# A change to a kernel

A Trainium2 kernel in raw Bass. Each change is traced through the code before it is run; then its result is given, and at the end why.

## The inputs

From the reference program:

~~~python
kernel_name = 'mk_flamingo_gated_d2_seqx_r8_112fb4'
~~~

The reference program's inputs, by name, type and shape:

~~~text
x: float32 [64, 64, 128]
ctx_1024: float32 [64, 64, 128]
g_xattn: float32 [2]
g_ffn: float32 [2]
L0_xattn_wq: float32 [128, 128]
L0_xattn_wk: float32 [128, 128]
L0_xattn_wv: float32 [128, 128]
L0_xattn_wo_w: float32 [128, 128]
L0_xattn_wo_b: float32 [128]
L0_ffn_gate_w: float32 [64, 128]
L0_ffn_gate_bias: float32 [64]
L0_ffn_Wg: float32 [64, 88, 128]
L0_ffn_Wu: float32 [64, 88, 128]
L0_ffn_Wd: float32 [64, 128, 88]
L0_ffn_Sg: float32 [176, 128]
L0_ffn_Su: float32 [176, 128]
L0_ffn_Sd: float32 [128, 176]
L1_xattn_W_q: float32 [128, 128]
L1_xattn_b_q: float32 [128]
L1_xattn_W_k: float32 [128, 128]
L1_xattn_b_k: float32 [128]
L1_xattn_W_v: float32 [128, 128]
L1_xattn_b_v: float32 [128]
L1_xattn_W_o: float32 [128, 128]
L1_xattn_b_o: float32 [128]
L1_ffn_Wg: float32 [128, 8]
L1_ffn_W1: float32 [8, 128, 512]
L1_ffn_b1: float32 [8, 512]
L1_ffn_W2: float32 [8, 512, 128]
L1_ffn_b2: float32 [8, 128]
~~~

## The kernel

This version passes the check below. Parts that the changes do not touch are left out, as marked.

~~~python
import numpy as np
from contextlib import ExitStack
import concourse.bass as bass
from concourse import mybir
ALU = mybir.AluOpType
ACT = mybir.ActivationFunctionType
AX = mybir.AxisListType
F32 = mybir.dt.float32
F32R = mybir.dt.float32r
BF16 = mybir.dt.bfloat16
I32 = mybir.dt.int32
U32 = mybir.dt.uint32
P = 128
BATCH, SEQ, D = 64, 64, 128
TOK = BATCH * SEQ
HEADS, HD = 16, 8
EPS = 1e-5
MASKED = -1e30
GB = 4
GTOK = GB * SEQ
GROUPS = TOK // GTOK
LAGS = 6
STEPS = GROUPS + LAGS - 1
FULL = GROUPS + 2
STRIPS = 4
VW = HD + 1
E0, I0, TOPG0 = 64, 88, 4
RSCALE = 2.5
WROW = 2 * I0 + P
TILES = TOK // P
TOPK0 = 8
HALVES = 2
HGROUPS = GROUPS // HALVES
# ... lines 34 to 41 stand in the diff
SHB = TILES // 2
HRTB = BLOCKS // NB
RTB = HALVES * HRTB
NBT = SHB + RTB
XR = 3
YR = 2
SHIFT_AT = HRTB + 4
PIECES = 4
SOONER = 11
EARLY_GROUPS = SOONER // 2
LATE_RING = 7
COMBINE_AT = [HRTB + 7 + t * 11 // 3 for t in range(SOONER)]
FILL_GATHERS = (7, 7, 8)
TABLES_AT = (6, 18)
LATER = 5
FIRST_SHIFT = 12
EARLY = 5
E1, F1 = 8, 512
SHARED = 176
ROUTED0 = E0 * I0
CHUNKS = ((ROUTED0 + SHARED) // P + 1, E1 * F1 // P)
CW = (3 * P, 2 * P)
PERIOD = 11 * P
TOPK1 = 2
FC = F1 // P
ROW1 = P + E1
W1C, W2C, W2B, W1E, W1ROW = F1 + FC, F1 + FC, 2 * F1 + FC, 2 * F1 + FC + P, 2 * F1 + FC + ROW1
BLOCKS1 = TOK // HALVES * TOPK1 // P + E1
HROWS1 = E1 * CAP + E1 * P
ROWS1 = HALVES * HROWS1
BATCHES1 = BLOCKS1 // NB
RT1 = HALVES * BATCHES1
NBLOCKS1 = HALVES * BLOCKS1
WRING = 4
FTILES = 4
LATE_Y = (1, 6)
PARTS = ((0, 2), (2, 8), (8, 16), (16, 24), (24, 32))
C_ID, C_JM, C_HM, C_COS, C_SIN, C_BAND, C_TRI, C_END = 0, 128, 130, 134, 198, 262, 326, 390
B_LE, B_LT, B_BASE, B_ROW, B_AT, B_OFF, B_SHIFT, B_END = 0, 128, 192, 320, 512, 896, 1024, 1152
K_BASE, K_AT, K_OFF, K_NUM, K_BACK, K_NONE, K_ONE, K_END = 0, 16, 96, 112, 114, 146, 154, 218
K_FILE = K_END + E1 * ROW1
def constants():
# ... lines 84 to 88 left out
    half = D // 2
# ... lines 90 to 100 left out
def spread_rows():
# ... lines 102 to 106 left out
    for h in range(HALVES):
        b[0, B_BASE + h * E0:B_BASE + (h + 1) * E0] = e * (CAP - P)
        b[1, B_BASE + h * E0:B_BASE + (h + 1) * E0] = e * P
        b[2, B_BASE + h * E0:B_BASE + (h + 1) * E0] = h * E0 * (CAP - P)
        b[3, B_BASE + h * E0:B_BASE + (h + 1) * E0] = h * (HROWS - E0 * (CAP - P))
        b[:, B_AT + h * BLOCKS:B_AT + (h + 1) * BLOCKS] = np.arange(BLOCKS) + h * HROWS // P
        b[:, B_OFF + h * E0:B_OFF + (h + 1) * E0] = (e * CAP + h * HROWS) * D
        b[:, B_SHIFT + h * E0:B_SHIFT + (h + 1) * E0] = h * BLOCKS * P - (e * CAP + h * HROWS)
    b[:, B_ROW:B_AT] = np.arange(BLOCKS)
    k = np.zeros((P, K_FILE), np.float32)
    e = np.arange(E1)
    for h in range(HALVES):
        mine = slice(h * E1, (h + 1) * E1)
        k[0, K_BASE:K_AT][mine] = e * (CAP - P)
        k[1, K_BASE:K_AT][mine] = e * P
        k[2, K_BASE:K_AT][mine] = h * E1 * (CAP - P)
        k[3, K_BASE:K_AT][mine] = h * (HROWS1 - E1 * (CAP - P))
        k[4, K_BASE:K_AT][mine] = -1
        k[:, K_AT + h * BLOCKS1:K_AT + (h + 1) * BLOCKS1] = np.arange(BLOCKS1) + h * HROWS1 // P
        k[:, K_OFF:K_NUM][:, mine] = (e * CAP + h * HROWS1) * ROW1
# ... lines 127 to 131 left out
    pads[:, :, D:] = (TOK * TOPK1 + (E1 + e) * P + row[:, None])[:, :, None]
    return b, k
def build(nc, A, out):
    x_dram = A["x"].rearrange("b s d -> (b s) d").rearrange("(t p) d -> p t d", p=P)
    out_dram = out.rearrange("b s d -> (b s) d").rearrange("(t p) d -> p t d", p=P)
    with ExitStack() as ctx:
# ... lines 138 to 141 left out
        bank = [ctx.enter_context(nc.psum_tensor(f"bank{i}", [P, 512], F32)) for i in range(8)]
        score = bank[0:4]
        w0, w1, w2, w3 = bank[4:8]
        xs = nc.dram_tensor("expert_rows", (ROWS, D), I32).ap()
        flat = xs.rearrange("r d -> (r d)")
        ys = nc.dram_tensor("expert_results", (HALVES * BLOCKS * P, D), I32).ap()
        xs1 = nc.dram_tensor("expert_rows1", (ROWS1, ROW1), I32).ap()
        flat1 = xs1.rearrange("r d -> (r d)")
        ys1 = nc.dram_tensor("expert_results1", (TOK * TOPK1 + 2 * E1 * P, D), I32).ap()
        x = sb("x", [P, TOK])
        xn2T = sb("xn2T", [P, TILES, ROW1])
        xn2all = xn2T[:, :, 0:D]
# ... lines 154 to 157 left out
        blk = sb("blk", [P, B_END])
        lei = sb("lei", [P, P], BF16)
        ones = sb("ones", [P, P], BF16)
        base = sb("base", [P, HALVES, E0], BF16)
        total = sb("total", [P, HALVES, E0], BF16)
        one = sb("one", [P, 2])
        zero = sb("zero", [P, ROW1])
# ... lines 165 to 180 left out
        yg1 = late_rows[:].rearrange("p u t k d -> p (u t k d)").rearrange("p (t k d) -> p t k d", k=TOPK1, d=D)
# ... lines 182 to 188 left out
        nblk = sb("nblk", [P, 4, HALVES])
        wtot = sb("wtot", [P, TILES])
        gates = sb("gates", [P, 4])
        tabT = sb("tails", [1, HALVES * E0], I32)
        nblkP = sb("nblkP", [E0, HALVES, P])
        shift_row = sb("shift_row", [P, HALVES, E0])
        blk1 = sb("blk1", [P, K_END])
        base1 = sb("base1", [P, HALVES, E1], BF16)
        total1 = sb("total1", [P, HALVES, E1], BF16)
# ... lines 198 to 203 left out
        nblk1 = sb("nblk1", [P, 4, HALVES])
        ends1 = sb("ends1", [E1, HALVES, BLOCKS1])
        tabs1 = sb("tabs1", [1, 2 * E1 + 2 * NBLOCKS1], I32)
        tabT1 = tabs1[:, 0:HALVES * E1]
# ... lines 208 to 246 left out
        tabs = sb("tabs", [P, 1024], I32)
        junk = sb("junk", [P, 2, TOPK0, E0])
        tabW, tabR = tabs[0:1, 0:HALVES * BLOCKS], tabs[0:1, 512:512 + HALVES * BLOCKS]
# ... lines 250 to 271 left out
        s_wexp, s_pad = sem("experts_loaded"), sem("pads_zeroed")
        s_tail, s_scat = [[sem(f"{n}{h}") for h in range(HALVES)] for n in ("tails_zeroed", "rows_scattered")]
# ... lines 274 to 288 left out
        s_cnt, s_nb, s_tab = sem("blocks_summed"), sem("blocks_known"), sem("tables")
# ... lines 290 to 299 left out
        def layer_semaphores(L):
            names = (
# ... lines 302 to 304 left out
                "at", "at_copied", "y", "resid", "stats2", "varp2", "rstd2", "neg2", "xn2", "x2t", "x2t_copied",
# ... lines 306 to 318 left out
        def table_part(n):
            return [(h, n - TABLES_AT[h]) for h in range(HALVES) if 0 <= n - TABLES_AT[h] < 4]
        def has_group(j):
            return [0 <= j - lag < GROUPS for lag in range(LAGS)]
        def registers(eng, table, at, n, top):
            _, values = nc.values_load_multi_w_load_instructions(
                table[:, at:at + n], engines=(eng.engine,), min_val=0, max_val=top,
                skip_runtime_bounds_check_because="the table holds clamped block numbers")
            return values
# ... lines 328 to 330 left out
        STORED = [[((h * HRTB - u + YR - 1) // YR) * 16 for u in range(YR)] for h in range(1, HALVES + 1)]
        GATHERED = [(HTILES // 4 + rounds(u)) * TOPK0 * 16 for u in range(YR)]
        SCATTERED = [[GATHERED[u] + ((h * BATCHES1 - u + YR - 1) // YR) * NB * 16 for u in range(YR)] for h in range(1, HALVES + 1)]
# ... lines 334 to 336 left out
        def _(sp):
# ... lines 338 to 355 left out
                    sp.dma_start(bcol[:, 2:3], A["L1_bv"].rearrange("(n a) -> n a", a=1)).then_inc(S["others"], 16)
                    sp.dma_start(bcol[:, 0:1], A["L1_bq"].rearrange("(n a) -> n a", a=1)).then_inc(S["others"], 16)
                    sp.dma_start(bcol[:, 1:2], A["L1_bk"].rearrange("(n a) -> n a", a=1)).then_inc(S["others"], 16)
            def load_x(part):
                t, end = PARTS[part]
                sp.dma_start(x[:, t * P:end * P].rearrange("p (t d) -> p t d", d=P), x_dram[:, t:end, :]).then_inc(s_x[part], 16)
            mixed = A["mix0"].rearrange("p (c w) -> p c w", w=CW[0])
            def load_piece(e, c, times, q, r, n):
                experts, chunks = slice(e, e + 16 * (times - 1) + 1, 16), slice(c, c + 11 * (times - 1) + 1, 11)
                for half in range(2):
                    sp.dma_start(wexp[:, experts, half * I0 + q:half * I0 + q + n], mixed[:, chunks, half * P + r:half * P + r + n]).then_inc(s_wexp, 16)
                sp.dma_start(wexp[q:q + n, experts, 2 * I0:WROW], mixed[r:r + n, chunks, 2 * P:3 * P]).then_inc(s_wexp, 16)
            def load_experts():
                starts = sorted(set(range(0, PERIOD, I0)) | set(range(0, PERIOD, P)))
                for n, (i, k) in enumerate(zip(starts, starts[1:] + [PERIOD])):
                    sp.wait_ge(layers[0]["vp"], n // 3 + 1)
                    load_piece(i // I0, i // P, 5 if k <= SHARED else 4, i % I0, i % P, k - i)
            def load_mixture():
                mixed1 = A["mix1"].rearrange("p (e c a n) -> p e c a n", e=E1, c=FC, a=2)
                for e in range(E1):
                    sp.wait_ge(layers[1]["vp"], e + 1)
                    for a, at in ((0, 0), (1, W2C)):
                        sp.dma_start(wx[:, e, at:at + F1].rearrange("p (c n) -> p c n", c=FC), mixed1[:, e, :, a, :]).then_inc(s_ffw, 16)
                sp.dma_start(wx[:, :, W1E:W1ROW], A["sel1"][:, K_ONE:K_END].rearrange("p (e n) -> p e n", e=E1)).then_inc(s_ffw, 16)
                sp.dma_start(wx[:, :, F1:F1 + FC], A["b1"].rearrange("p (e c) -> p e c", e=E1)).then_inc(s_ffw, 16)
                for e in range(E1):
                    sp.dma_start(wx[:, e, W2B:W1E], A["L1_ffn_b2"][e:e + 1, :].to_broadcast([P, P])).then_inc(s_ffw, 16)
            def zero_late_tails(h):
                sp.wait_ge(l_tab, (1, 4)[h])
                for e in range(0, E1, 4):
                    for at in registers(sp, tabT1, h * E1 + e, 4, (ROWS1 - E1 * P - P) * ROW1):
                        sp.dma_start(flat1[bass.ds(at, P * ROW1)].rearrange("(p d) -> p d", d=ROW1), zero[:].bitcast(I32)).then_inc(s_tail[h], 16)
            def load_late_rows(m):
                if m == 0:
                    sp.wait_ge(s_comb, TILES * TOPK0)
                if m >= XR:
                    sp.wait_ge(l_xt, m - XR + 1)
                    sp.wait_ge(s_norm, 4 * HALVES + 3 * (m - XR + 1))
                rows[m] = registers(sp, tabR1, m * NB, NB, (ROWS1 - P) * ROW1)
# ... lines 395 to 401 stand in the diff
                if m >= XR:
                    sp.wait_ge(b_xt, SHB + m - XR + 1)
                rows[m] = registers(sp, tabR, m * NB, NB, (ROWS - P) * D)
                for b in range(NB):
                    sp.dma_start(xg[:, m % XR, b, :].bitcast(I32), flat[bass.ds(rows[m][b], P * D)].rearrange("(p d) -> p d", d=D)).then_inc(s_load[m % XR], 16)
            def load_results(h):
                for u in range(YR):
                    sp.wait_ge(s_gath[u], SCATTERED[h][u])
                for q in range(HTILES // FTILES):
                    t = h * HTILES + q * FTILES
                    if h:
                        sp.wait_ge(l_comb, (q + 1) * FTILES * TOPK1)
                    sp.dma_start(yg1[:, q * FTILES:(q + 1) * FTILES, :, :].bitcast(I32),
                                 ys1[t * P * TOPK1:(t + FTILES) * P * TOPK1, :].rearrange("(t p k) d -> p t k d", p=P, k=TOPK1)).then_inc(results_back(q)[0], 16)
            def store_out(h):
                for t in range(h * HTILES, (h + 1) * HTILES, FTILES):
                    sp.wait_ge(l_comb, (t + FTILES) * TOPK1)
                    sp.dma_start(out_dram[:, t:t + FTILES, :],
                                 x[:, t * P:(t + FTILES) * P].rearrange("p (t d) -> p t d", d=P)).then_inc(s_out, 16)
            load_x(0)
            sp.dma_start(cst[:], A["cst"]).then_inc(s_const, 16)
            first_weights(0, layers[0])
            sp.dma_start(blk[:], A["sel0"]).then_inc(s_spread, 16)
            sp.dma_start(blk1[:], A["sel1"][:, 0:K_END]).then_inc(s_spread, 16)
            load_x(1)
            small(0, layers[0])
            for part in range(2, len(PARTS)):
                load_x(part)
# ... lines 430 to 445 stand in the diff
            sp.wait_ge(layers[0]["qp"], GROUPS)
            sp.wait_ge(s_tab, 3)
            for m in range(RTB):
                if m == HRTB:
                    sp.wait_ge(s_tail[1], E0 * 16)
                    sp.wait_ge(s_scat[1], HTILES * TOPK0 * 16)
                    sp.wait_ge(s_tab, 6)
                load_rows(m)
                if m == 4:
                    sp.wait_ge(s_tab, 4)
                if 4 <= m < 4 + E0 // 8:
                    for e in (0, 4):
                        zero_tails(E0 + (m - 4) * 8 + e, 4)
                if m == HRTB // 2:
                    sp.wait_ge(s_slot, GROUPS * 2)
                    first_weights(1, layers[1])
                    small(1, layers[1])
            load_mixture()
            for h in range(HALVES):
                zero_late_tails(h)
                sp.wait_ge(l_tab, (3, 6)[h])
                sp.wait_ge(s_tail[h], (E0 + E1) * 16)
                sp.wait_ge(s_scat[h], HTILES * (TOPK0 + TOPK1) * 16)
                for m in range(h * BATCHES1, (h + 1) * BATCHES1):
                    load_late_rows(m)
                    if m == BATCHES1 + 5:
                        load_results(0)
            store_out(0)
            load_results(1)
            store_out(1)
            sp.wait_ge(s_out, TILES // FTILES * 16)
        N_FIRST, N_OTHERS = 3 * 16, 6 * 16
        N_MIX = (2 * E1 + 2 + E1) * 16
        N_EXP = 26 * 3 * 16
        @block.tensor
        def _(pe):
            ident = cst[:, C_ID:C_ID + P]
            def attention(L):
                S = layers[L]
                pe.wait_ge(s_setup, 5)
                pe.wait_ge(S["weights"], (L + 1) * N_FIRST)
                if L:
                    pe.wait_ge(S["others"], N_OTHERS)
                    pe.matmul(w2[:, 384:512], bcol[:, 2:3].to_broadcast([P, P]), wo[:], start=True, stop=True).then_inc(s_once, 1)
# ... lines 490 to 492 left out
                def step(j, f, m, v, b, r, k, piece=""):
# ... lines 494 to 528 left out
                    def values(u):
# ... lines 530 to 534 left out
                        for pair in range(4):
                            h = u * 4 + pair % 2 * 2
                            at = pair // 2 * 8 * VW + (u % 2 * 4 + pair % 2 * 2) * VW
                            for b2 in range(2):
                                mm = pe.matmul(w2[b2 * SEQ:(b2 + 1) * SEQ, at:at + 2 * VW],
# ... lines 540 to 572 left out
                    def back_attn():
# ... lines 574 to 581 left out
                        mm.then_inc(S["at"], 1)
# ... lines 583 to 623 left out
                        if piece == "out": back_out()
                        if piece == "turn": back_turn()
                        if piece == "logits": back_logits()
                        if piece == "rank": rank_rows()
                        return
                    if v: turn(0)
                    if r: back_turn()
                    if m: scores()
                    if r: back_logits()
                    if f: project_v()
                    if v: values(0); turn(1)
                    if b: back_attn()
                    if m: shift(0)
                    if f: turn_x()
                    if b: back_out()
                    if v: values(1); turn(2)
                    if m: shift(1)
                    if f: project_k()
                    if v: values(2); turn(3)
                    if m: shift(2)
                    if f: project_q()
                    if k: rank_rows()
                    if v: values(3)
                    if m: shift(3)
                slots(step, FULL)
                return step
            def late_tables(h, part, w):
                if part == 0:
                    pe.wait_ge(l_cum, (h + 1) * HGROUPS)
                    return pe.matmul(w[0:E1, 0:1], total1[:, h, :], ones[:, 0:1], start=True, stop=True, skip_group_check=True)
                if part == 1:
                    pe.wait_ge(l_nb, h * 5 + 4)
                    return pe.matmul(w[0:E1, 1:2], blk[0:E1, B_LE:B_LE + E1], nblk1[0:E1, 2, h:h + 1], start=True, stop=True, skip_group_check=True)
                pe.wait_ge(l_nb, h * 5 + 5)
                pe.matmul(w[0:1, 192:192 + BLOCKS1], one[0:E1, 0:1], ends1[:, h, :], start=True, stop=True, skip_group_check=True)
                return pe.matmul(w[0:1, 256:256 + BLOCKS1], nblk1[0:E1, 3, h:h + 1], ends1[:, h, :], start=True, stop=True, skip_group_check=True)
            def block_tables(h, part):
                mine = slice(h * BLOCKS, (h + 1) * BLOCKS)
                if part == 0:
# ... lines 663 to 673 stand in the diff
                    mm = pe.matmul(w2[0:1, mine], nblk[0:E0, 3, h:h + 1], work2[0:E0, 0, mine], start=True, stop=True, skip_group_check=True)
                mm.then_inc(s_cnt, 1)
            def experts(step):
                S = layers[0]
                pe.wait_ge(s_wexp, N_EXP)
                pe.wait_ge(S["probs"], GROUPS * 4)
                pe.wait_ge(S["pt_copied"], GROUPS * 4)
                pe.wait_ge(S["o_done"], GROUPS * 2)
                ident = cst[:, C_ID:C_ID + P]
                offsets = {}
                def turn_rows(n):
                    m = n - SHB
                    if m >= 0:
                        pe.wait_ge(s_load[m % XR], (m // XR + 1) * NB * 16)
                    if n > 1:
                        pe.wait_ge(b_xtc, n - 1)
                    for b in range(NB if m >= 0 else 2):
                        mm = pe.transpose(bank[n % 2][:, b * P:(b + 1) * P], xg[:, m % XR, b, :] if m >= 0 else xn2all[:, 2 * n + b, :], ident)
                    mm.then_inc(b_xt, 1)
                def gate_up(n):
                    m = n - SHB
                    pe.wait_ge(b_xtc, n + 1)
                    if m in (0, HRTB):
                        pe.wait_ge(s_tab, (2, 5)[m // HRTB])
                    if m >= 0:
                        offsets[m] = registers(pe, tabW, m * NB, NB, (E0 - 1) * WROW)
                    if n == SHB + 1:
                        pe.wait_ge(s_key, GROUPS)
                        pe.wait_ge(b_yc, SHB - 1)
                    for h in range(2):
                        if 0 < n <= SHB:
                            pe.wait_ge(b_h, 2 * (n - 1) + h + 1)
                        elif n > SHB + 1:
                            pe.wait_ge(b_h, 2 * (n - 2) + h + 1)
                        out = bank[(2 + 2 * (n % 2) if m >= 0 else 2) + h]
                        if m < 0:
                            mm = pe.matmul(out[:, 0:4 * I0], xgT[:, n % 2, h, :], wexp[:, E0:E0 + 2, 0:2 * I0], start=True, stop=True)
                        else:
                            for b in range(2):
                                mm = pe.matmul(out[:, b * 2 * I0:(b + 1) * 2 * I0], xgT[:, n % 2, 2 * h + b, :],
                                               wflat[:, bass.ds(offsets[m][2 * h + b], 2 * I0)], start=True, stop=True, skip_group_check=True)
                        mm.then_inc(b_gu, 1)
# ... lines 716 to 722 stand in the diff
                        mm = pe.transpose(bank[6][0:I0, b * P:(b + 1) * P], hm[:, n % 2, b, :], ident)
                    mm.then_inc(b_ht, 1)
                def down(n):
                    m = n - SHB
                    pe.wait_ge(b_htc, n + 1)
                    if n:
                        pe.wait_ge(b_yc, n)
                    if n == SHB - 1:
                        pe.wait_ge(S["lg_read"], GROUPS)
                    for b in range(NB):
                        if m < 0:
                            mm = pe.matmul(bank[4 if n < SHB - 1 else 7][:, b // 2 * P:(b // 2 + 1) * P], hT[0:I0, n % 2, b, :],
                                           wexp[0:I0, E0 + b % 2, 2 * I0:WROW], start=b % 2 == 0, stop=b % 2 == 1, skip_group_check=True)
                        else:
                            mm = pe.matmul(bank[7][:, b * P:(b + 1) * P], hT[0:I0, n % 2, b, :],
                                           wflat[0:I0, bass.ds(offsets[m][b] + 2 * I0, P)], start=True, stop=True, skip_group_check=True)
                    mm.then_inc(b_y, 1)
                turn_rows(0)
                gate_up(0)
                turn_rows(1)
                for n in range(NBT + 1):
                    if n + 1 < NBT: gate_up(n + 1)
                    if n + 2 < NBT: turn_rows(n + 2)
                    if n < NBT: turn_hidden(n)
                    if n: down(n - 1)
                    for h, part in table_part(n):
                        pe.wait_ge(b_htc, n + 1)
                        block_tables(h, part)
                    if n == 0: step(FULL, *has_group(FULL), "attn"); step(FULL, *has_group(FULL), "turn")
                    if n == 1: step(FULL, *has_group(FULL), "out"); step(FULL, *has_group(FULL), "logits")
                    if n == 3: step(FULL, *has_group(FULL), "rank")
                    if n == 5: step(FULL + 1, *has_group(FULL + 1), "turn"); step(FULL + 1, *has_group(FULL + 1), "rank")
                    if n == 6: step(FULL + 1, *has_group(FULL + 1), "logits")
                    if n == 10: step(FULL + 2, *has_group(FULL + 2), "rank")
            def late_experts(step):
                S = layers[1]
                pe.wait_ge(s_ffw, N_MIX)
                pe.wait_ge(l_tab, 3)
                pe.wait_ge(S["probs"], GROUPS * 4)
# ... lines 762 to 765 left out
                def turn_rows(m):
# ... lines 767 to 769 left out
                    for b in range(NB):
                        mm = pe.transpose(bank[0][:, b * P:(b + 1) * P], xg1[:, m % XR, b, 0:D], ident)
                    mm.then_inc(l_xt, 1)
                def up(i):
                    m = i // NB
                    if i % NB == 0:
                        pe.wait_ge(l_xtc, m + 1)
                        offsets[m] = registers(pe, tabW1, m * NB, NB, (E1 - 1) * W1ROW)
# ... lines 778 to 817 left out
        def _(act):
            def attention(L):
# ... lines 820 to 830 left out
                def step(j, f, m, v, b, r, k, piece=""):
# ... lines 832 to 855 left out
                    def copy_attn():
                        act.wait_ge(S["at"], B + 1)
# ... lines 858 to 934 left out
            def experts(step):
# ... lines 936 to 952 left out
                def store_rows(m):
                    act.wait_ge(b_yc, SHB + m + 1)
                    act.dma_start(ys[m * NB * P:(m + 1) * NB * P, :].rearrange("(b p) d -> p b d", p=P), yb[:, m % YR, :, :].bitcast(I32)).then_inc(s_store[m % YR], 16)
# ... lines 956 to 998 left out
        def _(dve):
# ... lines 1000 to 1007 left out
            dve.memset(zero[:, 0:D], 0.0)
            def constants_spread():
                dve.wait_ge(s_spread, 32)
                dve.tensor_copy(lei[:], blk[:, B_LE:B_LE + P]).then_inc(s_setup, 1)
                dve.tensor_copy(zero[:, D:ROW1], blk1[:, K_NONE:K_ONE]).then_inc(s_setup, 1)
                dve.tensor_copy(base1[:].rearrange("p h e -> p (h e)"), blk1[:, K_BASE:K_AT])
                dve.tensor_copy(base[:].rearrange("p h e -> p (h e)"), blk[:, B_BASE:B_ROW]).then_inc(s_setup, 1)
            dve.tensor_copy(vm[:].rearrange("p a b h x -> p (a b h) x")[:, :, HD].rearrange("p (n t) -> p n t", t=2),
                            cst[:, C_JM:C_JM + 2].unsqueeze(1).to_broadcast([P, 3 * GB * HEADS // 2, 2]))
            def attention(L):
                S = layers[L]
                E = (E0, E1)[L]
                def split_row():
                    at = L * 9
                    for i in range(3):
                        dve.wait_ge(s_row, at + 2 * i + 1)
                        a = dve.tensor_copy(row_part[:, i, :], row_f[:])
                        a.then_inc(s_row, 1)
                        if i < 2:
                            dve.wait_ge(s_row, at + 2 * i + 2)
                            a = dve.tensor_tensor(row_f[:], row_f[:], row_part[:, i, :], ALU.subtract)
                            a.then_inc(s_row, 1)
                    dve.wait_ge(s_row, at + 6)
                    dve.tensor_scalar(row_sum[:], row_part[:, 0, :], cst[:, C_ID:C_ID + 1], None, ALU.mult).then_inc(s_row, 1)
                    for i in (1, 2):
                        dve.wait_ge(s_row, at + 6 + i)
                        dve.scalar_tensor_tensor(row_sum[:], row_part[:, i, :], cst[:, C_ID + i:C_ID + i + 1], row_sum[:], ALU.mult, ALU.add).then_inc(s_row, 1)
                if L:
                    dve.wait_ge(S["others"], N_OTHERS)
                    dve.wait_ge(s_once, 2)
                    dve.tensor_tensor(row_f[:], w2[:, 384:512], brow[:, 0, :], ALU.add).then_inc(s_row, 1)
                dve.tensor_scalar(bk4[:], cst[:, C_HM:C_HM + 4], bcol[:, 1:2] if L else 0.0, None, ALU.mult).then_inc(S["prep"], 1)
# ... lines 1040 to 1048 left out
                def part_neg(part):
                    dve.wait_ge(S["rstd"], part * 2 + 2)
                    tiles = slice(*PARTS[part])
                    dve.scalar_tensor_tensor(nm[:, tiles], mv[:, tiles, 0], -1.0, rs[:, tiles], ALU.mult, ALU.mult).then_inc(S["neg"], 1)
                def part_stats(part):
                    norm_stats(part, PARTS[part][0], PARTS[part][1] - PARTS[part][0])
                def step(j, f, m, v, b, r, k, piece=""):
# ... lines 1056 to 1060 left out
                    def outs(q):
                        dve.wait_ge(S["op"], V * 4 + q * 2 + 2)
                        o = w2[:, 0:16 * VW].rearrange("p (t h x) -> p t h x", t=2, x=VW)
                        dve.reciprocal(rden[:], o[:, :, :, HD]).then_inc(S["rden"], 1)
                        dve.wait_ge(S["rden"], V * 2 + q + 1)
                        dve.tensor_tensor(on[:, V % 2, :, 64 * q:64 * q + 64].rearrange("p t (h d) -> p t h d", d=HD),
                                          o[:, :, :, 0:HD], rden[:].unsqueeze(3).to_broadcast([P, 2, 8, HD]),
                                          ALU.mult).then_inc(S["o_done"], 1)
                    def rotate(n, ready, read, added, out):
                        dve.wait_ge(ready, F + 1)
                        for h in range(2):
                            a = dve.tensor_tensor(rope[:, 2 * n + h, :].rearrange("p (b s) -> p b s", s=SEQ),
                                                  w0[:, h * GTOK:(h + 1) * GTOK].rearrange("p (b s) -> p b s", s=SEQ),
                                                  cst[:, C_COS + 64 * h:C_COS + 64 * h + 64].unsqueeze(1).to_broadcast([P, GB, 64]),
                                                  ALU.mult)
# ... lines 1076 to 1083 left out
                    def residual():
                        if L == 0 and B == 0:
                            dve.wait_ge(s_once, 1)
                            dve.tensor_scalar(gscale[:], gates[:, 2:3], RSCALE, None, ALU.mult)
                        dve.wait_ge(S["y"], B + 1)
                        xt = x[:, B * GTOK:(B + 1) * GTOK]
                        dve.scalar_tensor_tensor(xt, w1[:, 0:GTOK], gates[:, L:L + 1], xt, ALU.mult, ALU.add).then_inc(S["resid"], 1)
# ... lines 1091 to 1098 left out
                    def norm2_neg():
# ... lines 1100 to 1102 left out
                        dve.scalar_tensor_tensor(nm2[:], mv2[:, :, 0], -1.0, rs2[:], ALU.mult, ALU.mult).then_inc(S["neg2"], 1)
# ... lines 1104 to 1130 left out
                    def ranks(n):
# ... lines 1132 to 1141 left out
                        elif n == 1:
                            a = dve.scalar_tensor_tensor(e.rearrange("p (t n) -> p t n", t=2), d.rearrange("p (t n) -> p t n", t=2), 0.0,
                                                         cst[:, C_TRI:C_END].unsqueeze(1).to_broadcast([P, 2, 64]), ALU.is_equal, ALU.mult)
# ... lines 1145 to 1149 left out
                    def keep_groups():
                        dve.wait_ge(S["route"], R * 5 + 5)
                        dve.scalar_tensor_tensor(masked[:].rearrange("p (g e) -> p g e", e=8), rank[:].unsqueeze(2).to_broadcast([P, 16, 8]),
                                                 float(TOPG0), choice[:].rearrange("p (g e) -> p g e", e=8), ALU.is_lt, ALU.mult).then_inc(S["chain"], 1)
# ... lines 1154 to 1163 left out
                    def pick_three():
# ... lines 1165 to 1169 left out
                        dve.scalar_tensor_tensor(wst[:, R * 2:R * 2 + 2, :].rearrange("p t e -> p (t e)"), rest[:], MASKED * 0.5, sc[:],
                                                 ALU.is_lt, ALU.mult)
                    def count_rows():
# ... lines 1173 to 1177 left out
                        with nc.allow_low_precision(reason="each sum is a whole number of at most 16"):
# ... lines 1179 to 1182 left out
                    def choose(n):
# ... lines 1184 to 1188 left out
                        if n == 0:
# ... lines 1190 to 1193 left out
                            dve.tensor_tensor(xn2T[:, R * 2:R * 2 + 2, D:ROW1], ranked,
                                              blk1[:, K_BACK + R * 2:K_BACK + R * 2 + 2].unsqueeze(2).to_broadcast([P, 2, E1]), ALU.add)
                            dve.tensor_scalar(masks1[:, R % 4, 0:2, :], ranked, float(TOPK1), None, ALU.is_lt).then_inc(l_mask, 1)
                            a = dve.tensor_tensor(one_hot, ranked.unsqueeze(2).to_broadcast([P, 2, TOPK1, E1]),
                                                  blk1[:, K_NUM:K_BACK].unsqueeze(1).unsqueeze(3).to_broadcast([P, 2, TOPK1, E1]), ALU.is_equal)
                        elif n == 1:
                            dve.wait_ge(S["a2v"], R + 1)
                            a = dve.tensor_tensor(parts, one_hot, sc[:, 0:2 * E1].rearrange("p (t e) -> p t e", e=E1).unsqueeze(2).to_broadcast([P, 2, TOPK1, E1]),
                                                  ALU.mult)
# ... lines 1203 to 1208 left out
                        else:
                            a = dve.scalar_tensor_tensor(weights, weights, gates[:, 3:4], wsum[:].unsqueeze(2).to_broadcast([P, 2, TOPK1]), ALU.mult, ALU.mult)
                        a.then_inc(S["chain"], 1)
                    def count_late_rows():
# ... lines 1213 to 1217 left out
                        with nc.allow_low_precision(reason="each sum is a whole number of at most 16"):
# ... lines 1219 to 1222 left out
                    def slot_late_rows(n):
                        spots = picked[:, 2:4, :, :]
                        if n == 0:
                            dve.wait_ge(l_rank, K + 1)
                            if K % HGROUPS == HGROUPS - 1:
                                tails = slice(K // HGROUPS * E1, (K // HGROUPS + 1) * E1)
                                dve.scalar_tensor_tensor(tabT1[:, tails], w1[0:1, 0:E1], float(ROW1), blk1[0:1, K_OFF + tails.start:K_OFF + tails.stop],
                                                         ALU.mult, ALU.add).then_inc(l_tab, 1)
                            if K:
                                dve.wait_ge(l_slot, K * 2)
                            dve.tensor_tensor(spots, chosen[:, K * 2:K * 2 + 2, :, :],
                                              w1[:, 384:384 + 2 * E1].rearrange("p (t e) -> p t e", e=E1).unsqueeze(2).to_broadcast([P, 2, TOPK1, E1]),
                                              ALU.mult).then_inc(l_place, 1)
# ... lines 1236 to 1242 left out
                    def key_rows():
                        dve.wait_ge(s_rank, K + 1)
                        if K % HGROUPS == HGROUPS - 1:
                            tails = slice(K // HGROUPS * E0, (K // HGROUPS + 1) * E0)
                            dve.scalar_tensor_tensor(tabT[:, tails], w1[0:1, 0:E0], float(D), blk[0:1, B_OFF + tails.start:B_OFF + tails.stop],
                                                     ALU.mult, ALU.add).then_inc(s_tab, 1)
                        dve.tensor_tensor(key[:, K * 2:K * 2 + 2, :], w1[:, 384:512].rearrange("p (t e) -> p t e", e=E0),
                                          masks[:, K % 4, 0:2, :], ALU.mult).then_inc(s_key, 1)
# ... lines 1251 to 1313 left out
                        if b: residual()
                        if m: max_rows(3)
                        if b: norm2_neg()
                        if r: choose(0); count_late_rows()
                        if f: bias_queries()
                        if r: choose(1); choose(2)
                        if k: slot_late_rows(0)
                        if r: choose(3)
                        if v: outs(1)
                        if k: slot_late_rows(1)
                        if r: choose(4); choose(5)
                        if EARLY_GROUPS <= j + 1 < GROUPS: late_neg(j + 1)
                        for t in range(SOONER + 1, TILES):
                            if combined_at(t) == j: combine(t)
                if L == 0:
                    part_stats(0)
                    part_neg(0)
                    part_stats(1)
                    constants_spread()
                    part_neg(1)
                slots(step, FULL)
                return step
            def late_tables(h, part, w):
                at = h * 5
                if part == 0:
                    n = [nblk1[0:E1, i, h:h + 1] for i in range(4)]
                    dve.tensor_scalar(n[0], w[0:E1, 0:1], P / 2 - 0.5, 1.0 / P, ALU.add, ALU.mult).then_inc(l_nb, 1)
                    dve.wait_ge(l_nb, at + 1)
                    dve.tensor_scalar(n[1], n[0], ROUND, None, ALU.add).then_inc(l_nb, 1)
                    dve.wait_ge(l_nb, at + 2)
                    dve.tensor_scalar(n[2], n[1], -ROUND, None, ALU.add).then_inc(l_nb, 1)
                    dve.wait_ge(l_nb, at + 3)
                    dve.tensor_scalar(n[3], n[2], -float(P * ROW1), float(CAP * ROW1), ALU.mult, ALU.add).then_inc(l_nb, 1)
                elif part == 1:
                    dve.tensor_scalar(ends1[:, h, :], blk[0:E1, B_ROW:B_ROW + BLOCKS1], w[0:E1, 1:2], None, ALU.is_ge).then_inc(l_nb, 1)
                else:
                    mine = slice(h * BLOCKS1, (h + 1) * BLOCKS1)
                    dve.tensor_scalar(tabW1[:, mine], w[0:1, 192:192 + BLOCKS1], float(E1 - 1), float(W1ROW), ALU.min, ALU.mult).then_inc(l_tab, 1)
                    dve.scalar_tensor_tensor(tabR1[:, mine], blk1[0:1, K_AT + mine.start:K_AT + mine.stop], float(P * ROW1), w[0:1, 256:256 + BLOCKS1],
# ... lines 1353 to 1359 stand in the diff
                    dve.wait_ge(s_nb, at + 1)
                    dve.tensor_scalar(nblk[0:E0, 1, one_half], nblk[0:E0, 0, one_half], ROUND, None, ALU.add).then_inc(s_nb, 1)
                    dve.wait_ge(s_nb, at + 2)
                    dve.tensor_scalar(nblk[0:E0, 2, one_half], nblk[0:E0, 1, one_half], -ROUND, None, ALU.add).then_inc(s_nb, 1)
                    dve.wait_ge(s_nb, at + 3)
                    dve.tensor_copy(nblkP[:, h, :], nblk[0:E0, 2, one_half].to_broadcast([E0, P])).then_inc(s_nb, 1)
                    dve.tensor_scalar(nblk[0:E0, 3, one_half], nblk[0:E0, 2, one_half], -float(P * D), float(CAP * D), ALU.mult, ALU.add).then_inc(s_nb, 1)
                elif part == 1:
                    dve.scalar_tensor_tensor(shift_row[:, h, :], w2[:, 128 + h * E0:128 + (h + 1) * E0], float(P), blk[:, B_SHIFT + ours.start:B_SHIFT + ours.stop],
                                             ALU.mult, ALU.add).then_inc(s_shift, 1)
                    dve.tensor_scalar(work2[0:E0, 0, mine], blk[0:E0, B_ROW:B_AT], w2[0:E0, 4 + h:5 + h], None, ALU.is_ge).then_inc(s_nb, 1)
# ... lines 1371 to 1377 stand in the diff
                        dve.wait_ge(b_act, 2 * n + h + 1)
                        if h == 0 and n > 1:
                            dve.wait_ge(b_ht, n - 1)
                        dve.tensor_tensor(hm[:, n % 2, 2 * h:2 * h + 2, :], hs[:, n % 2, 2 * h:2 * h + 2, :],
                                          bank[(2 + 2 * (n % 2) if n >= SHB else 2) + h][:, 0:4 * I0].rearrange("p (b g i) -> p b g i", b=2, g=2)[:, :, 1, :],
                                          ALU.mult).then_inc(b_h, 1)
                def copy_hidden(n):
                    dve.wait_ge(b_ht, n + 1)
                    if n > 1:
                        dve.wait_ge(b_y, n - 1)
                    dve.tensor_copy(hT[0:I0, n % 2, :, :].rearrange("p b n -> p (b n)"), bank[6][0:I0, :]).then_inc(b_htc, 1)
                def add_shared(n):
                    dve.wait_ge(b_y, n + 1)
                    xt = x[:, n * 2 * P:(n + 1) * 2 * P]
                    dve.scalar_tensor_tensor(xt, bank[4 if n < SHB - 1 else 7][:, 0:2 * P], gates[:, 2:3], xt, ALU.mult, ALU.add).then_inc(b_yc, 1)
                def shift_keys(h, part):
                    tiles = slice(h * HTILES, (h + 1) * HTILES)
                    mine, moved = key[:, tiles, :], work2[:].rearrange("p a n -> p (a n)").rearrange("p (t e) -> p t e", e=E0)
                    at = 1 + h * 5
                    if part == 0:
                        dve.wait_ge(s_shift, at)
                        dve.scalar_tensor_tensor(moved, mine, 0.0, shift_row[:, h, :].unsqueeze(1).to_broadcast([P, HTILES, E0]),
                                                 ALU.is_gt, ALU.mult).then_inc(s_shift, 1)
                        dve.wait_ge(s_shift, at + 1)
                        dve.tensor_tensor(moved, moved, mine, ALU.add).then_inc(s_shift, 1)
                    elif part < 3:
                        dve.wait_ge(s_shift, at + 2)
                        for t in range((part - 1) * HTILES // 2, part * HTILES // 2):
                            a = dve.max(top8y[:, t, :], moved[:, t, :])
                        if part == 2:
                            a.then_inc(s_shift, 1)
                    else:
                        dve.wait_ge(s_shift, at + 3)
                        dve.wait_ge(s_scat[h], HTILES * TOPK0 * 16)
                        dve.tensor_scalar(slot[:, tiles, :], top8y[:], -1.0, None, ALU.add).then_inc(s_shift, 1)
                def pick_weights(t):
                    found = junk[:, t % 2, :, :]
                    if t > 1:
                        dve.wait_ge(s_wk, (t - 1) * 3)
# ... lines 1417 to 1419 left out
                    dve.tensor_tensor(found, found, wst[:, t, :].unsqueeze(1).to_broadcast([P, TOPK0, E0]), ALU.mult).then_inc(s_wk, 1)
                    dve.wait_ge(s_wk, t * 3 + 2)
                    dve.tensor_reduce(wk[:, t, :], found, AX.X, ALU.add).then_inc(s_wk, 1)
                def scale_weights(h):
                    tiles = slice(h * HTILES, (h + 1) * HTILES)
                    sums, mine = wtot[:, tiles], wk[:, tiles, :]
                    dve.wait_ge(s_wk, (h + 1) * HTILES * 3)
                    dve.tensor_reduce(sums, mine, AX.X, ALU.add).then_inc(s_norm, 1)
# ... lines 1428 to 1432 left out
                    dve.scalar_tensor_tensor(mine, mine, gscale[:, 0:1], sums.unsqueeze(2).to_broadcast([P, HTILES, TOPK0]),
                                             ALU.mult, ALU.mult).then_inc(s_norm, 1)
# ... lines 1435 to 1483 left out
            def late_neg(g):
# ... lines 1485 to 1487 left out
                dve.scalar_tensor_tensor(nm[:, tiles], mv[:, tiles, 0], -1.0, rs[:, tiles], ALU.mult, ALU.mult).then_inc(S["neg"], 1)
# ... lines 1489 to 1491 left out
            def combine_part(t, part):
# ... lines 1493 to 1497 left out
                for k in range(part * 2, part * 2 + 2):
                    if k:
                        dve.wait_ge(s_comb, t * TOPK0 + k)
                    dve.scalar_tensor_tensor(xt, rows[:, k, :], wk[:, t, k:k + 1], xt, ALU.mult, ALU.add).then_inc(s_comb, 1)
            def late_experts(step):
                offsets = {}
                def copy_weights(i):
# ... lines 1505 to 1509 left out
                    if b == 0:
                        offsets[m] = registers(dve, tabW1, m * NB, NB, (E1 - 1) * W1ROW)
# ... lines 1512 to 1521 left out
                def find_back(m):
                    own = picked[:, 8:10, :, :].rearrange("p t k e -> p (t k) e")
                    done = 4 * HALVES + 3 * m
# ... lines 1525 to 1527 left out
                    for b in range(NB):
                        a = dve.tensor_tensor(own[:, b, :], xg1[:, m % XR, b, D:ROW1], wxflat[:, bass.ds(offsets[m][b] + W1E, E1)], ALU.mult)
# ... lines 1530 to 1534 left out
                def combine(t):
# ... lines 1536 to 1539 left out
                    for k in range(TOPK1):
                        if k:
                            dve.wait_ge(l_comb, t * TOPK1 + k)
                        dve.scalar_tensor_tensor(xt, yg1[:, t % HTILES, k, :], wk1[:, t, k:k + 1], xt, ALU.mult, ALU.add).then_inc(l_comb, 1)
# ... lines 1544 to 1570 left out
        def _(pool):
            def scatter(i):
# ... lines 1573 to 1575 left out
                pool.indirect_dma_start(xs, bass.IndirectOffsetOnAxis(ap=slot[:, t, k:k + 1], axis=0),
                                        xn2all[:, t, :].bitcast(I32), None).then_inc(s_scat[g // HGROUPS], 16)
            def gather(i):
# ... lines 1579 to 1593 left out
                pool.indirect_dma_start(rows[:, k, :].bitcast(I32), None, ys,
                                        bass.IndirectOffsetOnAxis(ap=slot[:, t, k:k + 1], axis=0)).then_inc(ready, 16)
            def scatter_late(i):
# ... lines 1597 to 1599 left out
                pool.indirect_dma_start(xs1, bass.IndirectOffsetOnAxis(ap=slot1[:, t, k:k + 1], axis=0),
                                        xn2T[:, t, :].bitcast(I32), None).then_inc(s_scat[t // HTILES], 16)
            def send_back(m):
                pool.wait_ge(s_norm, 4 * HALVES + 3 * (m + 1))
# ... lines 1604 to 1606 left out
                for b in range(NB):
                    i = m * NB + b
                    pool.indirect_dma_start(ys1, bass.IndirectOffsetOnAxis(ap=back[:, i:i + 1], axis=0),
                                            yb1[:, m % YR, b, :].bitcast(I32), None).then_inc(s_gath[m % YR], 16)
# ... lines 1611 to 1670 left out
def kernel(**inputs):
    import concourse.bacc as _bacc
    from concourse.bass_utils import run_bass_kernel_spmd as _run
    I = {k: np.asarray(v) for k, v in inputs.items()}
# ... lines 1675 to 1677 left out
    a["ctxT"] = np.repeat(I["ctx_1024"].transpose(2, 0, 1)[:, :, None], 2, axis=2).reshape(D, 2 * TOK)
# ... lines 1679 to 1690 left out
    gate, up, down = np.zeros((3, rows, D), np.float32)
    gate[:ROUTED0], up[:ROUTED0] = I["L0_ffn_Wg"].reshape(ROUTED0, D), I["L0_ffn_Wu"].reshape(ROUTED0, D)
    gate[ROUTED0:ROUTED0 + SHARED], up[ROUTED0:ROUTED0 + SHARED] = I["L0_ffn_Sg"], I["L0_ffn_Su"]
    down[:ROUTED0] = I["L0_ffn_Wd"].transpose(0, 2, 1).reshape(ROUTED0, D)
    down[ROUTED0:ROUTED0 + SHARED] = I["L0_ffn_Sd"].T
    turned = [w.reshape(CHUNKS[0], P, D).transpose(2, 0, 1) for w in (gate, up)]
    a["mix0"] = np.concatenate(turned + [down.reshape(CHUNKS[0], P, D).transpose(1, 0, 2)], axis=2).reshape(P, -1)
    w1 = I["L1_ffn_W1"].transpose(1, 0, 2).reshape(D, CHUNKS[1], P)
    w2 = I["L1_ffn_W2"].reshape(CHUNKS[1], P, D).transpose(1, 0, 2)
    a["mix1"] = np.concatenate([w1, w2], axis=2).reshape(P, -1)
# ... lines 1701 to 1707 left out
    out = nc.dram_tensor("out_0", (BATCH, SEQ, D), F32, kind="ExternalOutput").ap()
# ... lines 1709 to 1711 left out
~~~

## The check

Each version is built for the chip and then run in the instruction-level simulator with its race detector on. The run must end, and the outputs must be finite and agree with the reference within bounds. A version can fail by a data race, a semaphore race, a deadlock, NaN or inf, wrong values, a read of memory that it has not written, or a refusal by the build. The simulator fills memory that was never written with NaN and refuses most reads of bytes that still belong to an earlier tile.

## Change 1, to the kernel above

~~~diff
--- before.py
+++ after.py
@@ -34,8 +34,7 @@
 HTILES = TILES // HALVES
 CAP = TOK // HALVES + P
 BLOCKS = TOK // HALVES * TOPK0 // P + E0
-DUMMIES = E0
-HROWS = E0 * CAP + DUMMIES * P
+HROWS = E0 * CAP + P
 ROWS = HALVES * HROWS
 ROUND = 12582912.0
 NB = 4
@@ -395,7 +394,7 @@
                 for b in range(NB):
                     sp.dma_start(xg1[:, m % XR, b, :].bitcast(I32), flat1[bass.ds(rows[m][b], P * ROW1)].rearrange("(p d) -> p d", d=ROW1)).then_inc(s_load[m % XR], 16)
             def zero_tails(first_tail, n):
-                for at in registers(sp, tabT, first_tail, n, (ROWS - DUMMIES * P - P) * D):
+                for at in registers(sp, tabT, first_tail, n, (ROWS - 2 * P) * D):
                     sp.dma_start(flat[bass.ds(at, P * D)].rearrange("(p d) -> p d", d=D), zero[:, 0:D].bitcast(I32)).then_inc(s_tail[first_tail // E0], 16)
             rows = {}
             def load_rows(m):
@@ -430,16 +429,15 @@
             load_experts()
             sp.wait_ge(s_setup, 7)
             for h in range(HALVES):
-                for i in range(DUMMIES):
-                    at = h * HROWS + E0 * CAP + i * P
-                    sp.dma_start(xs[at:at + P, :], zero[:, 0:D].bitcast(I32)).then_inc(s_pad, 16)
+                at = h * HROWS + E0 * CAP
+                sp.dma_start(xs[at:at + P, :], zero[:, 0:D].bitcast(I32)).then_inc(s_pad, 16)
                 at = h * HROWS1 + E1 * CAP
                 sp.dma_start(xs1[at:at + E1 * P, :].rearrange("(e p) w -> p e w", p=P),
                              A["sel1"][:, K_END:K_FILE].rearrange("p (e w) -> p e w", e=E1).bitcast(I32)).then_inc(s_pad, 16)
             sp.wait_ge(s_tab, 1)
             for e in range(0, E0, 4):
                 zero_tails(e, 4)
-            sp.wait_ge(s_pad, HALVES * (DUMMIES + 1) * 16)
+            sp.wait_ge(s_pad, HALVES * 2 * 16)
             sp.wait_ge(s_tail[0], E0 * 16)
             sp.wait_ge(s_scat[0], HTILES * TOPK0 * 16)
             sp.wait_ge(layers[0]["vp"], GROUPS)
@@ -663,11 +661,11 @@
                     pe.wait_ge(s_cum, (h + 1) * HGROUPS)
                     mm = pe.matmul(w2[0:E0, h:h + 1], total[:, h, :], ones[:, 0:1], start=True, stop=True, skip_group_check=True)
                 elif part == 1:
-                    pe.wait_ge(s_nb, h * 6 + 5)
+                    pe.wait_ge(s_nb, h * 7 + 5)
                     pe.matmul(w2[0:E0, 4 + h:5 + h], blk[0:E0, B_LE:B_LE + E0], nblk[0:E0, 2, h:h + 1], start=True, stop=True, skip_group_check=True)
                     mm = pe.matmul(w2[:, 128 + h * E0:128 + (h + 1) * E0], nblkP[:, h, :], blk[0:E0, B_LT:B_BASE], start=True, stop=True, skip_group_check=True)
                 elif part == 2:
-                    pe.wait_ge(s_nb, h * 6 + 6)
+                    pe.wait_ge(s_nb, h * 7 + 6)
                     mm = pe.matmul(w2[0:1, mine], one[0:E0, 0:1], work2[0:E0, 0, mine], start=True, stop=True, skip_group_check=True)
                 else:
                     pe.wait_ge(s_tab, (2, 5)[h])
@@ -716,7 +714,7 @@
                 def turn_hidden(n):
                     pe.wait_ge(b_h, 2 * n + 2)
                     for h, part in table_part(n - 1):
-                        pe.wait_ge((s_nb, s_nb, s_tab, s_tab)[part], h * 6 + (1, 6)[part] if part < 2 else (part, 3 + part)[h])
+                        pe.wait_ge((s_nb, s_nb, s_tab, s_tab)[part], h * 7 + (1, 6)[part] if part < 2 else (part, 3 + part)[h])
                     if n:
                         pe.wait_ge(b_htc, n)
                     for b in range(NB):
@@ -1353,7 +1351,7 @@
                                              ALU.mult, ALU.add).then_inc(l_tab, 1)
             def block_tables(h, part):
                 one_half, mine, ours = slice(h, h + 1), slice(h * BLOCKS, (h + 1) * BLOCKS), slice(h * E0, (h + 1) * E0)
-                at = h * 6
+                at = h * 7
                 dve.wait_ge(s_cnt, h * 4 + part + 1)
                 if part == 0:
                     dve.tensor_scalar(nblk[0:E0, 0, one_half], w2[0:E0, one_half], P / 2 - 0.5, 1.0 / P, ALU.add, ALU.mult).then_inc(s_nb, 1)
@@ -1371,7 +1369,9 @@
                 elif part == 2:
                     dve.tensor_scalar(tabW[:, mine], w2[0:1, mine], float(E0 - 1), float(WROW), ALU.min, ALU.mult).then_inc(s_tab, 1)
                 else:
-                    dve.scalar_tensor_tensor(tabR[:, mine], blk[0:1, B_AT + mine.start:B_AT + mine.stop], float(P * D), w2[0:1, mine], ALU.mult, ALU.add).then_inc(s_tab, 1)
+                    dve.scalar_tensor_tensor(tabR[:, mine], blk[0:1, B_AT + mine.start:B_AT + mine.stop], float(P * D), w2[0:1, mine], ALU.mult, ALU.add).then_inc(s_nb, 1)
+                    dve.wait_ge(s_nb, at + 7)
+                    dve.tensor_scalar(tabR[:, mine], tabR[:, mine], float((h * HROWS + E0 * CAP) * D), None, ALU.min).then_inc(s_tab, 1)
             def experts(step):
                 def hidden(n):
                     for h in range(2):
~~~

### Trace

**Step 1. The hunks.**
- Constants: `DUMMIES` goes, and `HROWS = E0 * CAP + P`. This moves `ROWS`, `xs`, and the columns `B_BASE`, `B_AT`, `B_OFF` and `B_SHIFT` of `blk`.
- `zero_tails`: the register bound becomes `(ROWS - 2 * P) * D`.
- SP pads: one zero DMA into `xs` per half, and the `s_pad` wait becomes `HALVES * 2 * 16`.
- PE `block_tables` and `turn_hidden`: the `s_nb` stride per half goes from 6 to 7.
- DVE `block_tables`: `at = h * 7`. Part 3 increments `s_nb`, waits, clamps `tabR` in place, then increments `s_tab`.

**Step 2. Sizes.** `CAP` = 2048 + 128 = 2176. `BLOCKS` = 2048·8/128 + 64 = 192. `E0 * CAP` = 139264. `HROWS` was 147456 and is now 139392. `ROWS` is 278784. `xs` shrinks with `ROWS`, and no SBUF tile grows.

**Step 3. Is the new base still exact in bf16?** `base` is BF16 and is copied from `blk[:, B_BASE:B_ROW]`. Row 3 holds `h * (HROWS - E0 * (CAP - P))`, which was 147456 − 131072 = 16384, a power of two. It is now 139392 − 131072 = 8320 = 65·128. The factor 65 needs seven significant bits and bf16 carries eight, so 8320 survives. Row 0 (e·2048), row 1 (e·128) and row 2 (131072) are unchanged and have at most six significant bits. Their fp32 sum, e·2176 + 139392 for half 1, is exact and far under 2^24.

**Step 4. Do the other columns follow?** `B_AT` uses `h * HROWS // P` = 139392/128 = 1089, with no remainder. `B_OFF` is `(e * CAP + h * HROWS) * D`, a multiple of 16384. Its largest value is (137088 + 139392)·128 = 35389440, exact in fp32. Adding count·128 still gives 128 times an integer below 2^19, so `tabT` is exact. `B_SHIFT` subtracts the same `e * CAP + h * HROWS` that the base added, so the shifted key is block position plus rank, independent of `HROWS`. Rows of `ys` stay where they were.

**Step 5. Tail bound.** The largest tail start is expert 63, half 1, count 2048: 137088 + 139392 + 2048 = 278528 rows. `ROWS - 2 * P` = 278784 − 256 = 278528, so the bound is met with equality. That DMA covers 278528..278655, and the dummy starts at 139392 + 139264 = 278656. In half 0 the largest tail ends at 139264, exactly where that half's dummy begins. Tails and pads do not overlap.

**Step 6. What does `tabR` hold before the clamp?** `nblk[…,3,…]` is (CAP − n·P)·D, and the matmul sums it over the experts whose blocks have ended. For block b past the used total N, all 64 have ended. The address is (h·HROWS + b·128 + 64·2176 − 128·N)·D, which is (h·HROWS + E0·CAP + (b − N)·128)·D. N is at least 128, so b − N reaches up to 63; the old version had 64 dummy blocks for this. Now only b = N lies on the pad. Unclamped, b = N+1 in half 0 would read half 1's rows, and in half 1 would leave `xs`. The new line, `float((h * HROWS + E0 * CAP) * D), None, ALU.min`, sends all of them to the one dummy.

**Step 7. Does the clamp damage used blocks?** Used blocks of expert e start at e·2176 + i·128. The largest is 63·2176 + 15·128 plus the half base, below 139264 plus the base. The minimum leaves them alone.

**Step 8. Precision and legality of the clamp.** VectorE computes in fp32, exact for integers only below 2^24, and the half 1 clamp is 278656·128 = 35667968. Every value in `tabR` is a multiple of 16384 (this one is 2177·16384), so int32 to fp32 and back loses nothing. `tabR` is one partition of SBUF, with an immediate scalar and identical input and output addresses. The overlap is total rather than partial, so the two-port hazard of a shifted source does not arise. The SP bound `(ROWS - P) * D` is also 278656·128, equal to the clamp.

**Step 9. The in-place read.** A DVE result read by the next DVE instruction needs a semaphore; the Trainium skill, VectorE page, says the DRAIN does not make it safe. The first write carries `.then_inc(s_nb, 1)`, `dve.wait_ge(s_nb, at + 7)` follows, and only then does the clamp read.

**Step 10. Counting `s_nb`.** Part 0 increments five times: three `nblk` stages, `nblkP`, and `nblk` row 3. Part 1 increments once (6) and part 3 once (7). `table_part` with `TABLES_AT = (6, 18)` places half 0 at n = 6..9 and half 1 at n = 18..21, so half 0 ends at 7 before half 1 starts.
- Half 1 DVE waits 8, 9 and 10 match its first three stages, and 14 matches part 3.
- PE part 1 waits 12, part 2 waits 13.
- `turn_hidden` waits 1 and 6, then 8 and 13.

All increments come from DVE in order. Could the old 7 satisfy half 1's wait for 8? No, it is one short.

**Step 11. `s_tab`.** Part 3 still gives exactly one increment, now on the clamp. The order is `tabT` 1, `tabW` 2, `tabR` 3, then half 1's 4, 5, 6. SP's `wait_ge(s_tab, 3)` and `wait_ge(s_tab, 6)` therefore mean clamped addresses. PE's reuse of bank 6 in `turn_hidden` waits for the same values, after the only `w2` read of part 3, which precedes the clamp. No PE instruction has to run between the two DVE instructions, so no cycle forms.

**Step 12. Pads.** Each half issues one `xs` and one `xs1` DMA: 4·16 = 64, and the wait is 64, the full count. Both precede `load_rows`. Several loads may read the same zero block; they are reads only, into separate `xg` slots. Results are stored by `ys[m * NB * P:…]`, so dummies never share a destination. `tabW` is clamped to expert 63, so the weights read are real.

**Step 13. Half 1 traffic beside half 0 loads.** Half 0 now reads at most row 139391, and half 1 scatters and tails start at 139392. The clamp of step 6 is what keeps them apart. The omitted lines may contain further waits; none printed contradicts these counts.

**Step 14. Weighing.** No fault was found. The riskiest new access is the load of block N+1 and beyond, closed by the `ALU.min` line and by `wait_ge(s_nb, at + 7)` before it. The bf16 base, the other likely casualty, stays exact at 8320. The forecast is a pass.

Verdict before the run: it passes the check (chance of passing: 91 in 100).

### Result

The version passed the check. It also gave the right result on a Trainium2 chip.

## Why change 1 passed

A near version failed with a data race:

~~~text
PsumBankConflict: PSUM bank conflict (core 0): PE WRITE(bank6) and the earlier DVE READ(bank6) both use PSUM bank 6, partitions 0-31, and nothing orders them: the earlier instruction is DVE instruction #1103 and engine PE is only synchronized with DVE instructions through #1102.
Prior Instruction I-23382 : DVE TensorScalarPtr wait:S[blocks_summed]>=5 out=[dt.float32@nblk_set+1:[[8, 64], [1, 1]]] in=[dt.float32@bank6_set+1:[[512, 64], [1, 1]], 63.5, 0.0078125] op0=AluOpType.add reverse0=False op1=AluOpType.mult reverse1=False apply_transpose=False is_tensor_scalar_addr=False is_scalar_tensor_tensor=False is_tensor_tensor_scan=False negate_second_output=False  update:S[blocks_known]++1
[cut]
~~~

From that version to this one:

~~~diff
--- before.py
+++ after.py
@@ -715,5 +715,5 @@
                     pe.wait_ge(b_h, 2 * n + 2)
                     for h, part in table_part(n - 1):
-                        pe.wait_ge((s_nb, s_nb, s_tab, s_tab)[part], h * 6 + (1, 6)[part] if part < 2 else (part, 3 + part)[h])
+                        pe.wait_ge((s_nb, s_nb, s_tab, s_tab)[part], h * 7 + (1, 6)[part] if part < 2 else (part, 3 + part)[h])
                     if n:
                         pe.wait_ge(b_htc, n)
~~~

The easiest place to break is the `s_nb` count. Part 3 on DVE now also increments `s_nb`, so each half adds 5 + 1 + 1 = 7. Half 0 ends at 7, and every wait of half 1 must use base 7.

PE reuses bank 6 (`w2`) for `pe.transpose(bank[6][0:I0, …` in `turn_hidden`, after DVE has read the block counts from it. In this version the half 1 wait is `h * 7 + 1` = 8. Only half 1's first `nblk` instruction, the one that reads `w2`, can raise the count to 8.

The near version kept `h * 6` there, which gives 7. Half 0's new part 3 increment already meets that, so the wait orders nothing in half 1. The message names that read: `S[blocks_summed]>=5` is `h * 4 + part + 1` for h=1, part=0; the input is bank 6; constants 63.5 and 0.0078125 are `P / 2 - 0.5` and `1.0 / P`; and it updates `blocks_known`. PE is synchronized one DVE instruction short, through #1102 and not #1103. The PE instruction is cut from the message and is likely the transpose.

The deciding rule, that a PE write and a DVE read of one bank and quadrant must be ordered, comes from the message and the PSUM page.

The trace in hindsight. The forecast was right. Step 10 decided it: it counts seven increments per half, sets the `turn_hidden` waits at 1 and 6, then 8 and 13, and asks whether the old 7 could satisfy the wait for 8; it is one short. Step 11 names bank 6 reuse only for part 3, while the near run broke at part 0. Recounted: 8320 = 65·128, 278656·128 = 35667968 = 2177·16384, and pads 4·16 = 64. The pass is consistent with the exact bf16 base, the clamp and the shared dummy block. Step 13 notes that omitted lines may hold more waits, but its finding rests on the printed `ALU.min`.

To carry over. When an added increment changes how far a semaphore advances per half, recompute every wait on it on every engine, including waits that only guard PSUM bank reuse, and check that the previous half's final count cannot meet the next half's first wait.
